# Moving half of the adjacency bit-packing conversion from the Vector engine to GpSimd during the first attention pass of layer 0, with a conversion semaphore per half

A Trainium2 kernel in raw Bass, reviewed for correctness before it was run.

## The reference

~~~python
import numpy as np
import jax
import jax.numpy as jnp
def _softmax(x, axis=-1):
    return jax.nn.softmax(x, axis=axis)
def _gelu(x):
    return jax.nn.gelu(x, approximate=True)
def _silu(x):
    return jax.nn.silu(x)
def _sigmoid(x):
    return jax.nn.sigmoid(x)
def _layernorm(x, axis=-1, eps=1e-5):
    m = jnp.mean(x, axis=axis, keepdims=True)
    v = jnp.var(x, axis=axis, keepdims=True)
    return (x - m) / jnp.sqrt(v + eps)
def _scatter_add(tgt, idx, src, axis=0):
    return tgt.at[idx].add(src)
def _segment_sum(src, seg, n):
    return jax.ops.segment_sum(src, seg, n)
kernel_name = 'mk_adj_resnorm_d4_adj_256_a24c0c'
def setup_inputs(seed: int = 0):
    np.random.seed(seed)
    _w = jnp.asarray
    def _rec_inputs():
        import jax
        import jax.numpy as jnp
        _gk = jax.random.key(seed)
        x = -0.000929 + 1 * jax.random.normal(jax.random.fold_in(_gk, 1), (4096, 256), jnp.float32)
        _w = (1.0 + jnp.arange(4096, dtype=jnp.float32)) ** -0.5
        _w = _w / _w.mean()
        _pij = jnp.clip(0.0078125 * _w[:, None] * _w[None, :], 0.0, 1.0)
        _a = jax.random.uniform(jax.random.fold_in(_gk, 2), (4096, 4096)) < _pij
        adj = _a.astype(jnp.int32)
        return x, adj
    x, adj = _rec_inputs()
    def _L0_gnn_setup():
        import jax, jax.numpy as jnp
        import numpy as np
        N = 4096
        F_IN = 256
        H = 4
        DH = 64
        key = jax.random.key(seed)
        k1, k2, k3, k4 = jax.random.split(key, 4)
        x = jax.random.normal(k1, (N, F_IN), dtype=jnp.float32)
        adj = jax.random.randint(k2, (N, N), 0, 2, dtype=jnp.int32)
        lim_w = float(np.sqrt(6.0 / (F_IN + DH)))
        W = jax.random.uniform(k3, (H, F_IN, DH), jnp.float32, -lim_w, lim_w)
        lim_a = float(np.sqrt(6.0 / (2 * DH + 1)))
        a = jax.random.uniform(k4, (H, 2 * DH, 1), jnp.float32, -lim_a, lim_a)
        return {'x': x, 'adj': adj, 'W': W, 'a': a}
    _L0_gnn_all = _L0_gnn_setup()
    _L0_gnn_in = {k: v for k, v in _L0_gnn_all.items() if k in ('W', 'a', )}
    del _L0_gnn_all
    def _L1_gnn_setup():
        import jax, jax.numpy as jnp
        import numpy as np
        N, IN_F, H, D = (4096, 256, 4, 64)
        NEG_BIG = -9000000000000000.0
        key = jax.random.key(seed)
        k1, k2, k3, k4, k5 = jax.random.split(key, 5)
        x = jax.random.normal(k1, (N, IN_F), dtype=jnp.float32)
        adj = jax.random.randint(k2, (N, N), 0, 2, dtype=jnp.int32)
        lim_w = float(np.sqrt(6.0 / (IN_F + H * D)))
        W = jax.random.uniform(k3, (IN_F, H * D), minval=-lim_w, maxval=lim_w, dtype=jnp.float32)
        lim_a = float(np.sqrt(6.0 / (2 * D + 1)))
        a1 = jax.random.uniform(k4, (D,), minval=-lim_a, maxval=lim_a, dtype=jnp.float32)
        a2 = jax.random.uniform(k5, (D,), minval=-lim_a, maxval=lim_a, dtype=jnp.float32)
        return {'x': x, 'adj': adj, 'W': W, 'a1': a1, 'a2': a2}
    _L1_gnn_all = _L1_gnn_setup()
    _L1_gnn_in = {k: v for k, v in _L1_gnn_all.items() if k in ('W', 'a1', 'a2', )}
    del _L1_gnn_all
    def _L2_gnn_setup():
        import jax, jax.numpy as jnp
        import numpy as np
        N = 8192
        F_IN = 256
        F_OUT = 256
        S = 128
        D_INNER = 512
        def _ln(x, g, b, eps=1e-05):
            m = x.mean(-1, keepdims=True)
            v = ((x - m) ** 2).mean(-1, keepdims=True)
            return (x - m) / jnp.sqrt(v + eps) * g + b
        key = jax.random.key(seed)
        ks = jax.random.split(key, 20)
        s = 0.05
        d = {}
        d['h'] = jax.random.normal(ks[0], (N, F_IN), dtype=jnp.float32)
        d['adj'] = jax.random.randint(ks[1], (N, N), 0, 2, dtype=jnp.int32)
        d['W'] = jax.random.normal(ks[2], (F_IN, F_OUT), dtype=jnp.float32) * s
        d['a_src'] = jax.random.normal(ks[3], (F_OUT, 1), dtype=jnp.float32) * s
        d['a_dst'] = jax.random.normal(ks[4], (F_OUT, 1), dtype=jnp.float32) * s
        d['W_bcdt'] = jax.random.normal(ks[5], (F_OUT, 3 * S), dtype=jnp.float32) * s
        d['b_bcdt'] = jnp.zeros((3 * S,), jnp.float32)
        d['abp_w'] = jax.random.normal(ks[6], (S, F_OUT), dtype=jnp.float32) * s
        d['abp_b'] = jnp.zeros((F_OUT,), jnp.float32)
        d['cp_w'] = jax.random.normal(ks[7], (S, 1), dtype=jnp.float32) * s
        d['cp_b'] = jnp.zeros((1,), jnp.float32)
        d['W_hz'] = jax.random.normal(ks[8], (F_OUT, 2 * D_INNER), dtype=jnp.float32) * s
        d['b_hz'] = jnp.zeros((2 * D_INNER,), jnp.float32)
        d['out_w'] = jax.random.normal(ks[9], (D_INNER, F_OUT), dtype=jnp.float32) * s
        d['out_b'] = jnp.zeros((F_OUT,), jnp.float32)
        d['fe1_w'] = jax.random.normal(ks[10], (F_OUT, D_INNER), dtype=jnp.float32) * s
        d['fe1_b'] = jnp.zeros((D_INNER,), jnp.float32)
        d['fe_ln_g'] = jnp.ones((D_INNER,), jnp.float32)
        d['fe_ln_b'] = jnp.zeros((D_INNER,), jnp.float32)
        d['fe2_w'] = jax.random.normal(ks[11], (D_INNER, F_OUT), dtype=jnp.float32) * s
        d['fe2_b'] = jnp.zeros((F_OUT,), jnp.float32)
        d['A'] = jax.random.uniform(ks[12], (S,), minval=1.0, maxval=64.0, dtype=jnp.float32)
        d['D'] = jnp.ones((1,), jnp.float32)
        d['g1_w'] = jax.random.normal(ks[13], (2 * F_OUT, 2 * F_OUT), dtype=jnp.float32) * s
        d['g1_b'] = jnp.zeros((2 * F_OUT,), jnp.float32)
        d['g_ln_g'] = jnp.ones((2 * F_OUT,), jnp.float32)
        d['g_ln_b'] = jnp.zeros((2 * F_OUT,), jnp.float32)
        d['g2_w'] = jax.random.normal(ks[14], (2 * F_OUT, F_OUT), dtype=jnp.float32) * s
        d['g2_b'] = jnp.zeros((F_OUT,), jnp.float32)
        d['ln_g'] = jnp.ones((F_OUT,), jnp.float32)
        d['ln_b'] = jnp.zeros((F_OUT,), jnp.float32)
        return d
    _L2_gnn_all = _L2_gnn_setup()
    _L2_gnn_in = {k: v for k, v in _L2_gnn_all.items() if k in ('W', 'a_src', 'a_dst', 'W_bcdt', 'b_bcdt', 'abp_w', 'abp_b', 'cp_w', 'cp_b', 'W_hz', 'b_hz', 'out_w', 'out_b', 'fe1_w', 'fe1_b', 'fe_ln_g', 'fe_ln_b', 'fe2_w', 'fe2_b', 'A', 'D', 'g1_w', 'g1_b', 'g_ln_g', 'g_ln_b', 'g2_w', 'g2_b', 'ln_g', 'ln_b', )}
    del _L2_gnn_all
    def _L3_gnn_setup():
        import jax, jax.numpy as jnp
        import numpy as np
        N, D_IN, D_OUT = (10000, 256, 256)
        key = jax.random.key(seed)
        k1, k2, k3, k4 = jax.random.split(key, 4)
        def xavier(k, shape, gain=1.414):
            fan_in, fan_out = (shape[0], shape[1])
            bound = gain * np.sqrt(6.0 / (fan_in + fan_out))
            return jax.random.uniform(k, shape, jnp.float32, -bound, bound)
        return {'input': jax.random.normal(k1, (N, D_IN), jnp.float32), 'adj': jax.random.randint(k2, (N, N), 0, 2, jnp.int32), 'M': N, 'W': xavier(k3, (D_IN, D_OUT)), 'b': jnp.zeros((D_OUT,), jnp.float32), 'a': xavier(k4, (D_OUT, 1))}
    _L3_gnn_all = _L3_gnn_setup()
    _L3_gnn_in = {k: v for k, v in _L3_gnn_all.items() if k in ('W', 'b', 'a', )}
    del _L3_gnn_all
    return {
        "x": x,
        "adj": adj,
        "L0_gnn_W": _L0_gnn_in["W"],
        "L0_gnn_a": _L0_gnn_in["a"],
        "L1_gnn_W": _L1_gnn_in["W"],
        "L1_gnn_a1": _L1_gnn_in["a1"],
        "L1_gnn_a2": _L1_gnn_in["a2"],
        "L2_gnn_W": _L2_gnn_in["W"],
        "L2_gnn_a_src": _L2_gnn_in["a_src"],
        "L2_gnn_a_dst": _L2_gnn_in["a_dst"],
        "L2_gnn_W_bcdt": _L2_gnn_in["W_bcdt"],
        "L2_gnn_b_bcdt": _L2_gnn_in["b_bcdt"],
        "L2_gnn_abp_w": _L2_gnn_in["abp_w"],
        "L2_gnn_abp_b": _L2_gnn_in["abp_b"],
        "L2_gnn_cp_w": _L2_gnn_in["cp_w"],
        "L2_gnn_cp_b": _L2_gnn_in["cp_b"],
        "L2_gnn_W_hz": _L2_gnn_in["W_hz"],
        "L2_gnn_b_hz": _L2_gnn_in["b_hz"],
        "L2_gnn_out_w": _L2_gnn_in["out_w"],
        "L2_gnn_out_b": _L2_gnn_in["out_b"],
        "L2_gnn_fe1_w": _L2_gnn_in["fe1_w"],
        "L2_gnn_fe1_b": _L2_gnn_in["fe1_b"],
        "L2_gnn_fe_ln_g": _L2_gnn_in["fe_ln_g"],
        "L2_gnn_fe_ln_b": _L2_gnn_in["fe_ln_b"],
        "L2_gnn_fe2_w": _L2_gnn_in["fe2_w"],
        "L2_gnn_fe2_b": _L2_gnn_in["fe2_b"],
        "L2_gnn_A": _L2_gnn_in["A"],
        "L2_gnn_D": _L2_gnn_in["D"],
        "L2_gnn_g1_w": _L2_gnn_in["g1_w"],
        "L2_gnn_g1_b": _L2_gnn_in["g1_b"],
        "L2_gnn_g_ln_g": _L2_gnn_in["g_ln_g"],
        "L2_gnn_g_ln_b": _L2_gnn_in["g_ln_b"],
        "L2_gnn_g2_w": _L2_gnn_in["g2_w"],
        "L2_gnn_g2_b": _L2_gnn_in["g2_b"],
        "L2_gnn_ln_g": _L2_gnn_in["ln_g"],
        "L2_gnn_ln_b": _L2_gnn_in["ln_b"],
        "L3_gnn_W": _L3_gnn_in["W"],
        "L3_gnn_b": _L3_gnn_in["b"],
        "L3_gnn_a": _L3_gnn_in["a"],
    }
def reference(x, adj, L0_gnn_W, L0_gnn_a, L1_gnn_W, L1_gnn_a1, L1_gnn_a2, L2_gnn_W, L2_gnn_a_src, L2_gnn_a_dst, L2_gnn_W_bcdt, L2_gnn_b_bcdt, L2_gnn_abp_w, L2_gnn_abp_b, L2_gnn_cp_w, L2_gnn_cp_b, L2_gnn_W_hz, L2_gnn_b_hz, L2_gnn_out_w, L2_gnn_out_b, L2_gnn_fe1_w, L2_gnn_fe1_b, L2_gnn_fe_ln_g, L2_gnn_fe_ln_b, L2_gnn_fe2_w, L2_gnn_fe2_b, L2_gnn_A, L2_gnn_D, L2_gnn_g1_w, L2_gnn_g1_b, L2_gnn_g_ln_g, L2_gnn_g_ln_b, L2_gnn_g2_w, L2_gnn_g2_b, L2_gnn_ln_g, L2_gnn_ln_b, L3_gnn_W, L3_gnn_b, L3_gnn_a):
    import jax
    import jax.numpy as jnp
    def _L0_gnn_ref(x, adj, W, a):
        import jax, jax.numpy as jnp
        import numpy as np
        N = 4096
        F_IN = 256
        H = 4
        DH = 64
        h = jnp.einsum('nf,hfd->hnd', x, W)
        a1 = a[:, :DH, 0]
        a2 = a[:, DH:, 0]
        s_src = jnp.einsum('hnd,hd->hn', h, a1)
        s_dst = jnp.einsum('hnd,hd->hn', h, a2)
        e = jax.nn.leaky_relu(s_src[:, :, None] + s_dst[:, None, :], 0.01)
        e = jnp.where(adj[None, :, :] == 0, -jnp.inf, e)
        alpha = jax.nn.softmax(e, axis=-1)
        out = jnp.einsum('hij,hjd->hid', alpha, h)
        out = out.transpose(1, 0, 2).reshape(N, H * DH)
        return jax.nn.elu(out)
    def _L1_gnn_ref(x, adj, W, a1, a2):
        import jax, jax.numpy as jnp
        import numpy as np
        N, IN_F, H, D = (4096, 256, 4, 64)
        NEG_BIG = -9000000000000000.0
        n = x.shape[0]
        h = (x @ W).reshape(n, H, D)
        si = jnp.einsum('nhd,d->nh', h, a1)
        sj = jnp.einsum('nhd,d->nh', h, a2)
        e = jax.nn.leaky_relu(si[:, None, :] + sj[None, :, :], negative_slope=0.2)
        e = jnp.where(adj[:, :, None] > 0, e, NEG_BIG)
        att = jax.nn.softmax(e, axis=1)
        out = jnp.einsum('ijh,jhd->ihd', att, h)
        return out.reshape(n, H * D)
    def _L2_gnn_ref(h, adj, W, a_src, a_dst, W_bcdt, b_bcdt, abp_w, abp_b, cp_w, cp_b, W_hz, b_hz, out_w, out_b, fe1_w, fe1_b, fe_ln_g, fe_ln_b, fe2_w, fe2_b, A, D, g1_w, g1_b, g_ln_g, g_ln_b, g2_w, g2_b, ln_g, ln_b):
        import jax, jax.numpy as jnp
        import numpy as np
        N = 8192
        F_IN = 256
        F_OUT = 256
        S = 128
        D_INNER = 512
        def _ln(x, g, b, eps=1e-05):
            m = x.mean(-1, keepdims=True)
            v = ((x - m) ** 2).mean(-1, keepdims=True)
            return (x - m) / jnp.sqrt(v + eps) * g + b
        Wh = h @ W
        e = Wh @ a_src + (Wh @ a_dst).T
        e = jnp.where(e > 0, e, 0.2 * e)
        e = jnp.where(adj > 0, e, jnp.float32(-9000000000000000.0))
        attn = jax.nn.softmax(e, axis=1)
        h_attn = attn @ Wh
        h_enh = jax.nn.silu(_ln(Wh @ fe1_w + fe1_b, fe_ln_g, fe_ln_b)) @ fe2_w + fe2_b
        BCdt = Wh @ W_bcdt + b_bcdt
        B, C, dt = jnp.split(BCdt, 3, axis=1)
        Asm = jax.nn.softmax(dt + A[None, :], axis=1)
        ab = Asm * B @ abp_w + abp_b
        hs = Wh * ab
        hz = hs @ W_hz + b_hz
        h_part, z = jnp.split(hz, 2, axis=1)
        hs = (h_part * jax.nn.silu(z) + h_part * D) @ out_w + out_b
        c_proj = C @ cp_w + cp_b
        hs = hs * (1.0 + c_proj)
        comb = jnp.concatenate([h_attn, hs], axis=1)
        g = jax.nn.sigmoid(jax.nn.silu(_ln(comb @ g1_w + g1_b, g_ln_g, g_ln_b)) @ g2_w + g2_b)
        fused = g * h_attn + (1.0 - g) * hs + h_enh
        return _ln(fused, ln_g, ln_b)
    def _L3_gnn_ref(input, adj, M, W, b, a):
        import jax, jax.numpy as jnp
        import numpy as np
        N, D_IN, D_OUT = (10000, 256, 256)
        h = jnp.tanh(input @ W + b)
        inp = input @ W
        e = (h @ a)[:, 0]
        valid = jnp.sum(h, axis=1) != 0
        mask = (adj[:M] > 0) & valid[None, :]
        neg = jnp.asarray(-1e+30, h.dtype)
        scores = jnp.where(mask, e[None, :], neg)
        m = jnp.max(scores, axis=1, keepdims=True)
        w = jnp.where(mask, jnp.exp(scores - m), 0.0)
        denom = jnp.sum(w, axis=1, keepdims=True)
        att = w / jnp.maximum(denom, 1e-30)
        return att @ inp
    x = _layernorm(x + _L0_gnn_ref(x, adj, L0_gnn_W, L0_gnn_a), axis=-1)
    x = _layernorm(x + _L1_gnn_ref(x, adj, L1_gnn_W, L1_gnn_a1, L1_gnn_a2), axis=-1)
    x = _layernorm(x + _L2_gnn_ref(x, adj, L2_gnn_W, L2_gnn_a_src, L2_gnn_a_dst, L2_gnn_W_bcdt, L2_gnn_b_bcdt, L2_gnn_abp_w, L2_gnn_abp_b, L2_gnn_cp_w, L2_gnn_cp_b, L2_gnn_W_hz, L2_gnn_b_hz, L2_gnn_out_w, L2_gnn_out_b, L2_gnn_fe1_w, L2_gnn_fe1_b, L2_gnn_fe_ln_g, L2_gnn_fe_ln_b, L2_gnn_fe2_w, L2_gnn_fe2_b, L2_gnn_A, L2_gnn_D, L2_gnn_g1_w, L2_gnn_g1_b, L2_gnn_g_ln_g, L2_gnn_g_ln_b, L2_gnn_g2_w, L2_gnn_g2_b, L2_gnn_ln_g, L2_gnn_ln_b), axis=-1)
    x = _layernorm(x + _L3_gnn_ref(x, adj, 4096, L3_gnn_W, L3_gnn_b, L3_gnn_a), axis=-1)
    return x
_drawn_inputs = setup_inputs
def setup_inputs(seed=0):
    import zlib
    import numpy as np
    out = dict(_drawn_inputs(seed))
    spreads = {'L2_gnn_b_bcdt': (0.0, 0.8),
     'L2_gnn_abp_b': (0.0, 0.1),
     'L2_gnn_b_hz': (0.0, 0.1),
     'L2_gnn_out_b': (0.0, 0.1),
     'L2_gnn_fe1_b': (0.0, 0.1),
     'L2_gnn_fe_ln_g': (1.0, 0.2),
     'L2_gnn_fe_ln_b': (0.0, 0.1),
     'L2_gnn_fe2_b': (0.0, 0.1),
     'L2_gnn_g1_b': (0.0, 0.379),
     'L2_gnn_g_ln_g': (1.0, 0.6),
     'L2_gnn_g_ln_b': (0.0, 0.8),
     'L2_gnn_g2_b': (0.0, 0.8),
     'L2_gnn_ln_g': (1.0, 0.2),
     'L2_gnn_ln_b': (0.0, 0.1),
     'L3_gnn_b': (0.0, 0.407)}
    factors = {'L2_gnn_a_src': 4.372, 'L2_gnn_abp_w': 8.0, 'L2_gnn_A': 8.0}
    for name, (base, spread) in spreads.items():
        noise = np.random.default_rng([zlib.crc32(name.encode()), seed]).standard_normal(out[name].shape)
        drawn = base * np.exp(spread * noise) if base else spread * noise
        out[name] = jnp.asarray(drawn.astype(out[name].dtype))
    for name, factor in factors.items():
        out[name] = (out[name] * factor).astype(out[name].dtype)
    return out
~~~

## The kernel before

This version passed the check below.

Parts that the change does not touch are left out, as marked.

~~~python
from contextlib import ExitStack
import concourse.bass as bass
from concourse import mybir
ds = bass.ds
ALU = mybir.AluOpType
ACT = mybir.ActivationFunctionType
AX = mybir.AxisListType
RMAX = bass.bass_isa.ReduceOp.max
F32 = mybir.dt.float32
BF16 = mybir.dt.bfloat16
FP8 = mybir.dt.float8e4
U8 = mybir.dt.uint8
U32 = mybir.dt.uint32
I32 = mybir.dt.int32
P = 128
N = 4096
F = 256
T = N // P
QT = 4
QUADS = T // QT
H = 4
D = F // H
C = D + 1
PARTS = 3
KW = PARTS * C
GT = 4
GI = GT * P
NG = N // GI
BITS = 8
Q = T // BITS
WORDS = GI // 4
ONE = 0x40404040
BIG = 2.0 ** 60
SLOPES = (0.01, 0.2, 0.2)
EPS = 1e-5
CHUNK = 8
FIRST_CHUNKS = T // CHUNK
POOL_CHUNKS = {0: 3, 1: 3, 3: 1}
UNITS = NG * BITS
PACKED_FIRST = QUADS
PACKING = (T - PACKED_FIRST) // GT
DI = 512
SD = 128
ET = 2
EI = ET * P
EG = T // ET
CREDIT = 2
NORM_LINKS = {1: 4, 2: 2, 3: 1, 4: 2}
TURN = {0: 0, 1: 1, 3: 2}
# ... lines 50 to 54 left out
UP, DOWN = 2.0 ** 80, 2.0 ** -80
ROW_CAP, COL_CAP = 90.0, 70.0
VW = F + 1
class Chain:
    def __init__(self, sem):
        self.sem, self.start, self.local, self.base = sem, 0, 0, 0
    def enter(self, i, per):
        self.base, self.per, self.local = self.start + i * per, per, 0
    def settle(self):
        self.start += self.local
        self.base, self.local = self.start, 0
    def leave(self, trips):
        assert self.local == self.per, (self.local, self.per)
        self.start += trips * self.per
# ... lines 69 to 72 left out
def gnn_kernel(nc, A, out, last_layer=3):
    with ExitStack() as ctx:
        def sb(name, shape, dt=F32):
            return ctx.enter_context(nc.sbuf_tensor(name, shape, dt))
        def sem(name):
            return ctx.enter_context(nc.semaphore(name))
# ... lines 79 to 102 left out
        quot = sb("quot", [P, 3, GT, C])
        vtmp_pool = sb("vtmp_pool", [P, 2, CHUNK, C])
        vtmp_dve = rings[:, 0:CHUNK * 2 * C].bitcast(F32).rearrange("p (a n c) -> p a n c", a=2, c=C)
        prod = neg[:, :].rearrange("p s q w -> p (s q w)").bitcast(F32)[:, 0:2 * F].rearrange("p (s f) -> p s f", s=2)
# ... lines 107 to 111 left out
        powers = sb("powers", [P, BITS, P], BF16)
        adj_in = arena[:, 0:4096].bitcast(I32).rearrange("p (s n) -> p s n", s=2)
        adj_bf = arena[:, 4096:6144].bitcast(BF16).rearrange("p (s n) -> p s n", s=2)
        packed_bytes = packed[:, :, :].bitcast(U8)
        vroom = values[:, :, :, :].rearrange("p s t c -> p (s t c)").bitcast(F32)
# ... lines 117 to 125 left out
        xT = xT.rearrange("p (t k n) -> p t k n", t=QT, k=2)
        proom = vtmp_pool[:, :, :, :].rearrange("p a n c -> p (a n c)")
        class Room:
            def __init__(self, view):
# ... lines 130 to 162 left out
        room = Room(proom)
        ba, c_prod, est, base = room.take(ET, SD), room.take(SD), room.take(3, ET, 16), room.take(ET, F)
        wide_g = Room(sums[:, :, :, :, :].rearrange("p a t k c -> p (a t k c)")).take(ET, DI)
        wide_g_tanh = [powers[:, :, :].bitcast(F32).rearrange("p k n -> p (k n)")[:, 0:DI],
                       quot[:, :, :, :].rearrange("p a t c -> p (a t c)")[:, 0:DI]]
        ecol = sb("ecol", [P, 32])
        inv2 = sb("inv2", [P, 2, GT])
        f2, q2 = cmul[:, 0, 0, :], cmul[:, 1, 0, :]
        c_abp, c_hz, c_hz_half = ecol[:, 0:2], ecol[:, 2:10], ecol[:, 10:14]
        c_d, c_cp, top_dt, sum_dt, inv_dt, one_c = (ecol[:, i:i + 1] for i in (14, 15, 16, 18, 20, 22))
        c_d_twice = ecol[:, 28:29]
        attn_dram = nc.dram_tensor("attn_dram", [N, F], F32)[:, :]
        bank = [ctx.enter_context(nc.psum_tensor(f"bank{i}", [P, 512], F32)) for i in range(8)]
        src_dram = [nc.dram_tensor(f"src_dram{l}", [H * T, P], F32)[:, :] for l in range(3)]
        s_x = sem("x_loaded")
        s_w = sem("weights_loaded")
        s_wfix = sem("weights_fixed")
        s_adj = [sem("adj_loaded0"), sem("adj_loaded1")]
        s_adjbf = sem("adj_is_bf16")
        s_packmm = sem("pack_matmul")
        s_packed = sem("packed_stored")
        s_const = sem("constants_made")
        s_dve = sem("dve_chain")
        s_pool = sem("pool_chain")
        s_elumin = sem("elu_min")
        s_eluexp = sem("elu_exp")
        s_var = sem("variance_made")
        s_rstd = sem("rstd_made")
        s_xmade = sem("x_made")
        s_xkept = sem("x_kept")
        s_xtps = sem("xt_in_psum")
        s_xt = sem("xt_made")
        s_hps = sem("h_in_psum")
        s_h = sem("h_made")
        s_tanhin = sem("tanh_in_made")
        s_tanh = sem("tanh_made")
        s_srcps = sem("src_in_psum")
# ... lines 200 to 206 left out
        s_vfirst = sem("dve_values_made")
        s_vals = sem("values_made")
        s_srow = [sem("srow_loaded0"), sem("srow_loaded1")]
        s_above = sem("above_made")
# ... lines 211 to 246 left out
        SUMS = NG * H + 1
        @block.sync
        def _(sp):
# ... lines 250 to 257 left out
                    for s in range(2):
                        for hd in range(H):
                            load_vector(avec[:, s, hd * D:(hd + 1) * D], A["L0_gnn_a"][hd, s * D:(s + 1) * D, 0])
                    return
                sp.dma_start(weights[:, :, 0:F], A[f"L{l}_gnn_W"].rearrange("(k p) f -> p k f", p=P))\
                    .then_inc(s_w, 16)
                if l == 1:
                    for s, name in enumerate(("L1_gnn_a1", "L1_gnn_a2")):
                        for hd in range(H):
                            load_vector(avec[:, s, hd * D:(hd + 1) * D], A[name])
                elif l == 2:
                    load_vector(avec[:, 0, :], A["L2_gnn_a_src"][:, 0])
                    load_vector(avec[:, 1, :], A["L2_gnn_a_dst"][:, 0])
                else:
                    load_vector(avec[:, 0, :], A["L3_gnn_a"][:, 0])
                    load_vector(bvec[:, :], A["L3_gnn_b"])
            def load_adj(t):
                for half in range(2):
                    sp.wait_ge(s_adjbf, t * 2 + (half - 1))
                    sp.dma_start(adj_in[:, half, :], A["adj"][ds(t * P, P), half * 2048:(half + 1) * 2048])\
                        .then_inc(s_adj[half], 16)
            def score_rows(l):
                sp.wait_ge(s_src, l + 1)
                sp.dma_start(src_dram[l], srcT[:, :]).then_inc(s_srcst, 16)
                sp.wait_ge(s_srcst, 16 * (l + 1))
                flat = src_dram[l].rearrange("a b -> (a b)")
                def load(slot, grp):
                    sp.dma_start(srow[:, slot, :], flat[ds(grp * GI, GI)].partition_broadcast(P))\
                        .then_inc(s_srow[slot], 16)
                def load_next(gg, slot):
                    sp.wait_ge(s_above, (gg * 2 + (l * H * NG + slot - 1)) * BITS)
                    load(slot, gg * 2 + slot)
                if l == 2:
                    load(0, 0)
                    load(1, 1)
                    return load
                first = 0
                if l == 0:
                    load(0, 0)
                    load(1, 1)
                    with sp.Fori(0, PACKING // 2) as gg:
                        for slot in range(2):
                            for i in range(GT):
                                load_adj(gg * (2 * GT) + (PACKED_FIRST + slot * GT + i))
                            load_next(gg + 1, slot)
                    first = 1 + PACKING // 2
                with sp.Fori(first, H * NG // 2) as gg:
                    for slot in range(2):
# ... lines 306 to 343 left out
            load_weights(0)
            for half in range(2):
                sp.dma_start(adj_in[:, half, :], A["adj"][0:P, half * 2048:(half + 1) * 2048])\
                    .then_inc(s_adj[half], 16)
            with sp.Fori(1, PACKED_FIRST) as t:
                load_adj(t)
            for l in range(4):
# ... lines 351 to 364 left out
        loaded_weights = [16 * 10, 16 * 19, 16 * 22, 16 * 25]
        def value_parts(eng, chain, vtmp, kind, j0, n, p, slot):
            big, rest = vtmp[:, 0, 0:n, :], vtmp[:, 1, 0:n, :]
            e = emul[:, kind, ds(p, 1), ds(j0, n)].rearrange("p a n -> p n a")
            part = [values[:, slot, ds(j0, n), kind * KW + i * C:kind * KW + (i + 1) * C] for i in range(PARTS)]
            eng.tensor_copy(big[:, :, D:C], e)
            eng.tensor_tensor(big[:, :, 0:D], h[:, ds(j0, n), ds(p * D, D)],
# ... lines 372 to 384 left out
        VALUE_LINKS = 4
        @block.gpsimd
        def _(pool):
# ... lines 388 to 398 left out
            for k in range(BITS):
                last = pool.tensor_scalar(powers[:, k, :], ident[:, :], float(2 ** k), None, ALU.mult)
            last.then_inc(s_const, 1)
            chain.settle()
            def make_rstd(l, q):
                pool.wait_ge(s_var, q + ((l - 1) * QUADS + 1))
                pool.nop(nofuse=True)
                pool.tensor_scalar(lnst[:, :, 8:9], lnst[:, :, 7:8], EPS, None, ALU.add).then_inc(s_pool, 1)
                pool.wait_ge(s_pool, chain.next())
                pool.tensor_tensor(lnst[:, :, 9:10], lnst[:, :, 8:9],
                                   minus_half.unsqueeze(2).to_broadcast([P, QT, 1]), ALU.pow)\
                    .then_inc(s_rstd, 1)
            def rstd_of_quads(l):
                with pool.Fori(0, QUADS) as q:
                    chain.enter(q, 1)
                    make_rstd(l, q)
                chain.leave(QUADS)
            def stage_x():
                pool.wait_ge(s_x, 16)
                with pool.Fori(0, QUADS) as q:
                    pool.wait_ge(s_xtps, q * 2 + 1)
                    pool.nop(nofuse=True)
                    pool.tensor_copy(xs, x[:, ds(q * QT, QT), :]).then_inc(s_xmade, QT)
            def global_max(l):
                n = H if l < 2 else 1
                pool.wait_ge(s_pmax, l + 1)
                pool.partition_all_reduce(smax[:, 1, 0:n], smax[:, 0, 0:n], P, RMAX).then_inc(s_max, 1)
            def first_values(l):
                if l < 3:
                    pool.wait_ge(s_exps, l + 1)
                else:
                    pool.wait_ge(s_emul, 1)
                with pool.Fori(0, POOL_CHUNKS[l]) as c:
                    chain.enter(c, VALUE_LINKS)
                    value_parts(pool, chain, vtmp_pool, 0, c * CHUNK, CHUNK, 0, 0).then_inc(s_vals, 1)
                chain.leave(POOL_CHUNKS[l])
            def quotient(l, p, g, par):
                pool.wait_ge(s_sums, p * NG + g + (TURN[l] * SUMS + 3))
                pool.nop(nofuse=True)
                dst = h[:, ds(g * GT, GT), ds(p * D, D)]
                if l < 3:
                    c = [cmul[:, s, ds(p, 1), ds(g * GT, GT)].rearrange("p a n -> p n a")
                         .to_broadcast([P, GT, C]) for s in range(2)]
                    pool.tensor_tensor(quot[:, 0], sums[:, par, :, 0, :], c[0], ALU.mult)
                    pool.tensor_tensor(quot[:, 1], sums[:, par, :, 1, :], c[1], ALU.mult)\
                        .then_inc(s_pool, 1)
                    pool.wait_ge(s_pool, chain.next())
                    pool.nop(nofuse=True)
                    pool.tensor_tensor(quot[:, 2], quot[:, 0], quot[:, 1], ALU.add).then_inc(s_pool, 1)
                    pool.wait_ge(s_pool, chain.next())
                    pool.nop(nofuse=True)
                    total, inverse = quot[:, 2], quot[:, 0, :, 0:1]
                    pool.tensor_tensor(inverse, total[:, :, D:C], minus_one, ALU.pow)\
                        .then_inc(s_pool, 1)
                    pool.wait_ge(s_pool, chain.next())
                    pool.nop(nofuse=True)
                else:
                    total, inverse = sums[:, par, :, 0, :], quot[:, 1, :, 0:1]
                    pool.tensor_scalar(quot[:, 0, :, 0:1], total[:, :, D:C],
                                       2e-38, None, ALU.max).then_inc(s_pool, 1)
                    pool.wait_ge(s_pool, chain.next())
                    pool.nop(nofuse=True)
                    pool.tensor_tensor(inverse, quot[:, 0, :, 0:1], minus_one, ALU.pow)\
                        .then_inc(s_pool, 1)
                    pool.wait_ge(s_pool, chain.next())
                    pool.nop(nofuse=True)
                done = pool.tensor_tensor(dst, total[:, :, 0:D],
                                          inverse.to_broadcast([P, GT, D]), ALU.mult)
                done.then_inc(s_quot, 1)
            def attention(l):
                kinds = 2 if l < 3 else 1
                per_group = VALUE_LINKS * kinds + (3 if l < 3 else 2)
                for p in range(H if l < 3 else H - 1):
                    links = per_group - (0 if p < H - 1 else VALUE_LINKS * kinds)
                    if p < H - 1:
                        pool.wait_ge(s_unit, p * UNITS + (CREDIT + TURN[l] * H * UNITS))
                    with pool.Fori(0, NG // 2) as gg:
                        for par in range(2):
                            g = gg * 2 + par
                            chain.enter(g, links)
                            if p < H - 1:
                                for kind in range(kinds):
                                    made = value_parts(pool, chain, vtmp_pool, kind, g * GT, GT, p + 1, 1 - p % 2)
                                made.then_inc(s_vals, 1)
                            quotient(l, p, g, par)
                    chain.leave(NG)
                if l < 3:
                    return
                quotient(3, H - 1, 0, 0)
                quotient(3, H - 1, 1, 1)
                make_rstd(4, 0)
                chain.settle()
                with pool.Fori(1, NG // 2) as gg:
                    chain.enter(gg - 1, 2 * (2 + 1))
                    for par in range(2):
                        quotient(3, H - 1, gg * 2 + par, par)
                        make_rstd(4, gg * 2 + (par - 1))
                chain.leave(NG // 2 - 1)
                make_rstd(4, QUADS - 1)
                chain.settle()
            def rstd(stats, waits, at, signal):
                pool.wait_ge(waits, at)
                pool.nop(nofuse=True)
                pool.tensor_scalar(stats[:, 8:9], stats[:, 7:8], EPS, None, ALU.add).then_inc(s_pool, 1)
                pool.wait_ge(s_pool, chain.next())
                pool.nop(nofuse=True)
                pool.tensor_tensor(stats[:, 9:10], stats[:, 8:9], minus_half, ALU.pow).then_inc(signal, 1)
            def dense2():
# ... lines 507 to 549 left out
                with pool.Fori(1, EG) as i:
                    chain.enter(i - 1, 2 * ET + 2 * ET + 2 + 3 * ET)
                    step(i, True, True)
                chain.leave(EG - 1)
                step(EG, False, True)
                chain.settle()
# ... lines 556 to 571 left out
        def _(act):
            def dense(l, q):
                for half in range(2):
                    act.wait_ge(s_xtps, q * 2 + (l * 2 * QUADS + half + 2))
                    act.activation(xT[:, 2 * half:2 * half + 2].rearrange("p t k n -> p (t k n)"), bank[half][:, :],
                                   ACT.Copy).then_inc(s_xt, 1)
                if l > 0:
# ... lines 579 to 736 left out
        def _(pe):
            def dense(l, q):
                for half in range(2):
                    for i in (2 * half, 2 * half + 1):
                        pe.wait_ge(s_xmade, q * QT + (l * T + i + 1))
                        for k in range(2):
                            last = pe.transpose(bank[half][:, (i % 2 * 2 + k) * P:(i % 2 * 2 + k + 1) * P],
                                                xs[:, i, k * P:(k + 1) * P], ident[:, :])
                    last.then_inc(s_xtps, 1)
                pe.wait_ge(s_h, q * QT + (l * T + 1))
                width = F + 2 * H if l < 3 else F
                for i in range(QT):
                    pe.wait_ge(s_xt, q * 2 + (l * 2 * QUADS + i // 2 + 1))
                    for k in range(2):
                        last = pe.matmul(bank[2 + i][:, 0:width], xT[:, i, k, :], weights[:, k, 0:width],
                                         start=(k == 0), stop=(k == 1))
                    last.then_inc(s_hps, 1)
            def pack(t):
                for half in range(2):
                    pe.wait_ge(s_adjbf, t * 2 + half + 1)
                    pe.wait_ge(s_packed, t * 2 + (half + 1))
                    pe.nop(nofuse=True)
                    for q in range(2):
                        for k in range(BITS):
                            j = q * BITS + k
                            last = pe.matmul(bank[6 + half][:, q * P:(q + 1) * P],
                                             adj_bf[:, half, j * P:(j + 1) * P], powers[:, k, :],
                                             start=(k == 0), stop=(k == BITS - 1))
                    last.then_inc(s_packmm, 1)
            def src_rows(l):
                pe.wait_ge(s_h, T * (l + 1) + 1)
                pe.transpose(bank[4][:, 0:P], scores[:, 0:H, :].rearrange("p h t -> p (h t)"), ident[:, :])\
                    .then_inc(s_srcps, 1)
            def group(l, slot, par, at, packing=None):
                for k in range(BITS):
                    pe.wait_ge(s_sides, at * BITS + (TURN[l] * H * UNITS + k + 1 + CREDIT))
                    pe.nop(nofuse=True)
                    for q in range(Q):
                        v = values[:, slot, q * BITS + k, :]
                        first, final = (k == 0 and q == 0), (k == BITS - 1 and q == Q - 1)
                        for it in range(GT):
                            acc = bank[GT * par + it]
# ... lines 779 to 787 left out
                    last.then_inc(s_unit, 1)
                    if packing is not None and k % 2 == 0:
                        pack(packing + k // 2)
            def one_pass(l, slot, p):
                pe.wait_ge(s_vals, p * NG + (values_before(l) + POOL_CHUNKS[l]))
                pe.nop(nofuse=True)
                with pe.Fori(0, NG // 2) as gg:
# ... lines 795 to 798 left out
            def attention(l):
                pe.wait_ge(s_vfirst, first_values_until(l))
                if l > 0:
# ... lines 802 to 804 left out
                    return
                pe.wait_ge(s_vals, POOL_CHUNKS[0])
                for begin, end in ((0, PACKING), (PACKING, NG)):
                    with pe.Fori(begin, end) as g:
                        pe.wait_ge(s_sums, g + 2)
                        pe.nop(nofuse=True)
                        group(0, 0, 0, g, g * GT + PACKED_FIRST if begin == 0 else None)
                pe.wait_ge(s_sums, NG + 2)
                for p in range(1, H):
                    one_pass(0, p % 2, p)
            def attention2():
                with pe.Fori(0, NG // 2) as gg:
                    for par in range(2):
                        pe.wait_ge(s2_out, gg * 2 + (par - 1 + CREDIT))
                        pe.nop(nofuse=True)
                        for k in range(BITS):
                            pe.wait_ge(s2_w, gg * (2 * BITS) + (par * BITS + k + 1))
                            pe.nop(nofuse=True)
                            for q in range(Q):
                                for it in range(GT):
                                    last = pe.matmul(bank[GT * par + it][:, 0:VW],
                                                     w2[:, k % 2, q, it * P:(it + 1) * P], v2[:, q, k, :],
                                                     start=(k == 0 and q == 0), stop=(k == BITS - 1 and q == Q - 1))
                            last.then_inc(s2_unit, 1)
            def dense2():
# ... lines 830 to 834 left out
                def rows(m, t):
                    return [m[:, k, t * P:(t + 1) * P] for k in range(m.shape[1])]
                def blocks(m, a=None, b=None):
                    return [m[:, k, a:b] for k in range(m.shape[1])]
                def transposes(t, sources):
# ... lines 840 to 925 left out
            pe.wait_ge(s_x, 16)
            for i, signal in enumerate((s_unit, s_unit, s_packmm, s_packmm, s_xtps, s2_unit, s2_unit)):
                pe.transpose(bank[i][:, 0:P], ident[:, :], ident[:, :]).then_inc(signal, 1)
            for l in range(last_layer + 1):
# ... lines 930 to 945 left out
        def _(dve):
# ... lines 947 to 949 left out
                for k in range(2):
                    for s in range(2):
                        if l < 3:
                            product = prod[:, s, :]
                            dve.tensor_tensor(product, weights[:, k, 0:F], avec[:, s, :], ALU.mult).then_inc(s_dve, 1)
                            dve.wait_ge(s_dve, chain.next())
                            col = F + s * H
                            if l < 2:
                                dve.tensor_reduce(weights[:, k, col:col + H],
                                                  product.rearrange("p (h d) -> p h d", h=H), AX.X, ALU.add)\
                                    .then_inc(s_dve, 1)
                                dve.wait_ge(s_dve, chain.next())
                            else:
                                dve.tensor_reduce(weights[:, k, col:col + 1], product,
                                                  AX.X, ALU.add).then_inc(s_dve, 1)
                                dve.wait_ge(s_dve, chain.next())
                chain.settle()
                dve.memset(credits[:, 8 + l:9 + l], 0.0).then_inc(s_wfix, 1)
            def convert(t):
                for half in range(2):
                    dve.wait_ge(s_adj[half], (t + 1) * 16)
                    dve.wait_ge(s_packmm, t * 2 + (half + 1))
                    dve.tensor_scalar(adj_bf[:, half, :], adj_in[:, half, :], 0, None, ALU.is_gt)\
                        .then_inc(s_adjbf, 1)
            def store_packed(t):
                for half in range(2):
                    dve.wait_ge(s_packmm, t * 2 + (half + 1 + CREDIT))
                    dve.tensor_copy(packed_bytes[:, 2 * half:2 * half + 2, ds(t * P, P)],
                                    bank[6 + half][:, 0:2 * P].rearrange("p (q n) -> p q n", q=2))\
                        .then_inc(s_packed, 1)
            def pack(t):
                convert(t)
                store_packed(t)
            def norm_first(l, q):
                if l == 1:
                    dve.tensor_scalar(low, h[:, ds(q * QT, QT), :], 0.0, None, ALU.min).then_inc(s_elumin, 1)
            def norm_stats(l, q):
                xq, hq = (m[:, ds(q * QT, QT), :] for m in (x, h))
                if l == 1:
                    dve.wait_ge(s_eluexp, q + 1)
                    dve.tensor_tensor(low, hq, low, ALU.subtract).then_inc(s_dve, 1)
                    dve.wait_ge(s_dve, chain.next())
# ... lines 992 to 1009 left out
            def normalize(l, q):
                if l <= last_layer:
                    dve.wait_ge(s_xtps, q * 2 + (l * 2 * QUADS + 1))
                    if isinstance(q, int) and q == 0:
                        if l > 1:
                            dve.wait_ge(s_xkept, (l - 1) * QUADS)
# ... lines 1016 to 1023 left out
            def between(l):
                norm_first(l, 0)
                norm_stats(l, 0)
                if l == 3:
# ... lines 1028 to 1030 left out
                    with dve.Fori(2, QUADS) as q:
                        chain.enter(q - 2, NORM_LINKS[l] + 2)
                        normalize(l, q - 1)
                        tanh_in(q - 2)
                        norm_stats(l, q)
                        tanh_scores(q - 2)
                    chain.leave(QUADS - 2)
                    normalize(l, QUADS - 1)
                    for q in (QUADS - 2, QUADS - 1):
# ... lines 1040 to 1044 left out
                with dve.Fori(1, QUADS) as q:
                    chain.enter(q - 1, NORM_LINKS[l])
                    norm_first(l, q)
                    normalize(l, q - 1)
                    norm_stats(l, q)
                chain.leave(QUADS - 1)
                normalize(l, QUADS - 1)
            def tanh_in(q):
# ... lines 1053 to 1061 left out
            def rest_of_first_values(l):
                with dve.Fori(POOL_CHUNKS[l], FIRST_CHUNKS) as c:
                    chain.enter(c - POOL_CHUNKS[l], VALUE_LINKS)
                    value_parts(dve, chain, vtmp_dve, 0, c * CHUNK, CHUNK, 0, 0).then_inc(s_vfirst, 1)
                chain.leave(FIRST_CHUNKS - POOL_CHUNKS[l])
                dve.wait_ge(s_vfirst, first_values_until(l))
            def stats2():
# ... lines 1069 to 1071 left out
                dve.nop(nofuse=True)
                dve.tensor_scalar(emul[:, 0, 0, :], scores[:, H, :], smax[:, 1, 0:1], None, ALU.subtract)\
                    .then_inc(s_dve, 1)
                dve.wait_ge(s_dve, chain.next())
# ... lines 1076 to 1103 left out
            def attention2():
                for g in range(NG):
                    par = g % 2
                    for k in range(BITS):
# ... lines 1108 to 1124 left out
                        last.then_inc(s2_w, 1)
                        if k == 1 and g > 0:
                            invert2(g - 1, 1 - par)
                        if k == 3 and g + 1 < NG:
                            shift_row(g + 1, 1 - par)
                        if k == 5 and g + 1 < NG:
                            square_row(g + 1, 1 - par)
                invert2(NG - 1, 1)
                chain.settle()
            def stats(l):
# ... lines 1135 to 1142 left out
                if l == 3:
                    shifted.then_inc(s_shift, 1)
                    dve.tensor_scalar(zrow[:, 0, 0, :], scores[:, 0, :], 0.0, None, ALU.not_equal).then_inc(s_dve, 1)
                    dve.wait_ge(s_dve, chain.next())
                    dve.wait_ge(s_exps, 4)
# ... lines 1148 to 1158 left out
                dve.wait_ge(s_dve, chain.next())
                dve.tensor_scalar(az, z, SLOPES[l], None, ALU.mult).then_inc(s_dve, 1)
                dve.wait_ge(s_dve, chain.next())
                dve.tensor_tensor(m, z, az, ALU.max).then_inc(s_dve, 1)
                dve.wait_ge(s_dve, chain.next())
                dve.tensor_tensor(cmul[:, 0], z, m, ALU.subtract)
                dve.tensor_tensor(cmul[:, 1], az, m, ALU.subtract)
                dve.tensor_scalar(kscores[:, :, :], dst, BIG, None, ALU.mult).then_inc(s_shift, 1)
                chain.settle()
                dve.wait_ge(s_exps, l + 1)
                with dve.Fori(0, FIRST_CHUNKS) as c:
                    chain.enter(c, VALUE_LINKS + 1)
                    value_parts(dve, chain, vtmp_dve, 1, c * CHUNK, CHUNK, 0, 0).then_inc(s_dve, 1)
                    dve.wait_ge(s_dve, chain.next())
                chain.leave(FIRST_CHUNKS)
                rest_of_first_values(l)
            def evacuate(l, half, slot, count):
                kinds = 2 if l < 3 else 1
                dve.wait_ge(s_unit, count * BITS + (TURN[l] * H * UNITS + CREDIT))
                dve.wait_ge(s_quot, count + (TURN[l] * H * NG + CREDIT - 1))
                for it in range(GT):
                    parts = bank[GT * half + it][:, 0:kinds * KW].rearrange("p (k a c) -> p k c a", k=kinds, a=PARTS)
                    last = dve.tensor_reduce(sums[:, slot, it, 0:kinds, :], parts, AX.X, ALU.add)
                last.then_inc(s_sums, 1)
            LINKS = {0: 2 * BITS, 1: 2 * BITS, 3: 0}
# ... lines 1184 to 1206 left out
            def group(l, g, gg, par, banks_before, packing=None, norm=None):
                if norm is None:
                    chain.enter(g, LINKS[l])
                else:
                    chain.enter(norm, 2)
                for k in range(BITS):
                    unit = g * BITS + (TURN[l] * H * UNITS + k)
                    r = k % 2
                    shift = (6 - k, ALU.logical_shift_left) if k <= 6 else (1, ALU.logical_shift_right)
                    words = packed[:, :, ds(gg * (2 * WORDS) + par * WORDS, WORDS)]
                    if l == 3:
                        dve.wait_ge(s_unit, unit - 1 + CREDIT)
                        dve.tensor_scalar(edge[:, r], words, shift[0], ONE, shift[1], ALU.bitwise_and)\
                            .then_inc(s_sides, 1)
                    else:
                        dve.tensor_scalar(edge[:, r], words, shift[0], ONE, shift[1], ALU.bitwise_and)\
                            .then_inc(s_dve, 1)
                        dve.wait_ge(s_dve, chain.next())
                        dve.wait_ge(s_above, unit + 1)
                        dve.wait_ge(s_unit, unit - 1 + CREDIT)
                        dve.tensor_tensor(pos[:, r], edge[:, r], above[:, r].bitcast(U32), ALU.bitwise_and)\
                            .then_inc(s_dve, 1)
                        dve.wait_ge(s_dve, chain.next())
                        dve.tensor_tensor(neg[:, r], edge[:, r], pos[:, r], ALU.bitwise_xor).then_inc(s_sides, 1)
                    if k == (1 if packing is None else 0) and banks_before is not None:
                        evacuate(l, banks_before, 1 - par, g)
                    if packing is not None and k % 2 == 0:
                        convert(packing + k // 2)
                    if packing is not None and k % 2 == 1:
                        store_packed(packing + k // 2)
                    if norm is not None:
                        output_norm(norm, k)
            def one_pass(l, p, first=0):
                with dve.Fori(first, NG // 2) as gg:
                    for par in range(2):
                        group(l, p * NG + gg * 2 + par, gg, par, 1 - par)
            def attention(l):
                if l == 0:
                    for begin, end in ((0, PACKING // 2), (PACKING // 2, NG // 2)):
                        with dve.Fori(begin, end) as gg:
                            for par in range(2):
                                group(0, gg * 2 + par, gg, par, 0,
                                      gg * (2 * GT) + (PACKED_FIRST + par * GT) if begin == 0 else None)
                    evacuate(0, 0, 1, NG)
                    group(0, NG, 0, 0, None)
                    group(0, NG + 1, 0, 1, 0)
                    one_pass(0, 1, 1)
# ... lines 1254 to 1258 left out
                else:
# ... lines 1260 to 1264 left out
                    with dve.Fori(1, NG // 2) as gg:
                        for par in range(2):
                            group(3, gg * 2 + (last_pass + par), gg, par, 1 - par, norm=gg * 2 + (par - 2))
                    chain.leave(NG - 2)
                    evacuate(3, 1, 1, H * NG)
                    for q in (QUADS - 2, QUADS - 1):
# ... lines 1271 to 1274 left out
                if LINKS[l]:
                    chain.leave(H * NG)
                evacuate(l, 1, 1, H * NG)
            def dense2():
# ... lines 1279 to 1283 left out
                dve.wait_ge(s_dve, chain.next())
                dve.tensor_scalar(ecol[:, 24:25], c_cp, 1.0, None, ALU.add).then_inc(s_dve, 1)
                dve.wait_ge(s_dve, chain.next())
                dve.tensor_scalar(c_d_twice, c_d, 2.0, None, ALU.mult)
                dve.tensor_scalar(c_hz_half, c_hz[:, 4:8], 0.5, None, ALU.mult).then_inc(E.ready, 1)
                chain.settle()
                def both(name):
# ... lines 1291 to 1323 left out
                def step(i, new, old):
# ... lines 1325 to 1374 left out
                    if new:
# ... lines 1376 to 1382 left out
                        for t in range(ET):
                            last = dve.tensor_scalar(hs2[:, t, :], hs2[:, t, :], ecol[:, 22 + t:23 + t], None,
                                                     ALU.mult)
                        last.then_inc(E.hs2, 1)
# ... lines 1387 to 1400 left out
                with dve.Fori(1, EG) as i:
                    chain.enter(i - 1, 10 * ET + 5)
                    step(i, True, True)
                chain.leave(EG - 1)
                step(EG, False, True)
                chain.settle()
# ... lines 1407 to 1436 left out
def kernel(**inputs):
# ... lines 1438 to 1443 left out
    for name, a in inputs.items():
        a = _np.ascontiguousarray(a)
        arrays[f"in_{name}_dram"] = a
        args[name] = nc.dram_tensor(f"in_{name}_dram", a.shape, _mybir.dt.from_np(a.dtype),
                                    kind="ExternalInput").ap()
    out = nc.dram_tensor("out_0_dram", (N, F), F32, kind="ExternalOutput").ap()
    gnn_kernel(nc, args, out)
# ... lines 1451 to 1453 left out
~~~

## The change

During the first pass of layer 0 the Vector engine makes the edge masks, evacuates the sums and turns adjacency tiles 8 to 31 into bf16 for packing. The change gives the second half of each of these tiles to GpSimd, which spreads the four conversions of a group around its value making and its quotient. `s_adjbf` becomes one semaphore per half, so that the loads, the packing matmuls and the two converting engines each follow their own half. The aim is to shorten the Vector engine's work in the packing groups.

~~~diff
--- before.py
+++ after.py
@@ -177,9 +177,9 @@
         s_x = sem("x_loaded")
         s_w = sem("weights_loaded")
         s_wfix = sem("weights_fixed")
         s_adj = [sem("adj_loaded0"), sem("adj_loaded1")]
-        s_adjbf = sem("adj_is_bf16")
+        s_adjbf = [sem("adj_is_bf16_0"), sem("adj_is_bf16_1")]
         s_packmm = sem("pack_matmul")
         s_packed = sem("packed_stored")
         s_const = sem("constants_made")
         s_dve = sem("dve_chain")
@@ -272,9 +272,9 @@
                     load_vector(avec[:, 0, :], A["L3_gnn_a"][:, 0])
                     load_vector(bvec[:, :], A["L3_gnn_b"])
             def load_adj(t):
                 for half in range(2):
-                    sp.wait_ge(s_adjbf, t * 2 + (half - 1))
+                    sp.wait_ge(s_adjbf[half], t)
                     sp.dma_start(adj_in[:, half, :], A["adj"][ds(t * P, P), half * 2048:(half + 1) * 2048])\
                         .then_inc(s_adj[half], 16)
             def score_rows(l):
                 sp.wait_ge(s_src, l + 1)
@@ -431,8 +431,13 @@
                 with pool.Fori(0, POOL_CHUNKS[l]) as c:
                     chain.enter(c, VALUE_LINKS)
                     value_parts(pool, chain, vtmp_pool, 0, c * CHUNK, CHUNK, 0, 0).then_inc(s_vals, 1)
                 chain.leave(POOL_CHUNKS[l])
+            def convert(t):
+                pool.wait_ge(s_adj[1], (t + 1) * 16)
+                pool.wait_ge(s_packmm, t * 2 + 2)
+                pool.nop(nofuse=True)
+                pool.tensor_scalar(adj_bf[:, 1, :], adj_in[:, 1, :], 0, None, ALU.is_gt).then_inc(s_adjbf[1], 1)
             def quotient(l, p, g, par):
                 pool.wait_ge(s_sums, p * NG + g + (TURN[l] * SUMS + 3))
                 pool.nop(nofuse=True)
                 dst = h[:, ds(g * GT, GT), ds(p * D, D)]
@@ -471,8 +476,33 @@
                 for p in range(H if l < 3 else H - 1):
                     links = per_group - (0 if p < H - 1 else VALUE_LINKS * kinds)
                     if p < H - 1:
                         pool.wait_ge(s_unit, p * UNITS + (CREDIT + TURN[l] * H * UNITS))
+                    if l == 0 and p == 0:
+                        with pool.Fori(0, PACKING // 2) as gg:
+                            for par in range(2):
+                                g = gg * 2 + par
+                                t = gg * (2 * GT) + (PACKED_FIRST + par * GT)
+                                chain.enter(g, links)
+                                convert(t)
+                                for kind in range(kinds):
+                                    made = value_parts(pool, chain, vtmp_pool, kind, g * GT, GT, 1, 1)
+                                    if kind == 0:
+                                        convert(t + 1)
+                                made.then_inc(s_vals, 1)
+                                convert(t + 2)
+                                quotient(0, 0, g, par)
+                                convert(t + 3)
+                        with pool.Fori(PACKING // 2, NG // 2) as gg:
+                            for par in range(2):
+                                g = gg * 2 + par
+                                chain.enter(g, links)
+                                for kind in range(kinds):
+                                    made = value_parts(pool, chain, vtmp_pool, kind, g * GT, GT, 1, 1)
+                                made.then_inc(s_vals, 1)
+                                quotient(0, 0, g, par)
+                        chain.leave(NG)
+                        continue
                     with pool.Fori(0, NG // 2) as gg:
                         for par in range(2):
                             g = gg * 2 + par
                             chain.enter(g, links)
@@ -752,9 +782,9 @@
                                          start=(k == 0), stop=(k == 1))
                     last.then_inc(s_hps, 1)
             def pack(t):
                 for half in range(2):
-                    pe.wait_ge(s_adjbf, t * 2 + half + 1)
+                    pe.wait_ge(s_adjbf[half], t + 1)
                     pe.wait_ge(s_packed, t * 2 + (half + 1))
                     pe.nop(nofuse=True)
                     for q in range(2):
                         for k in range(BITS):
@@ -964,14 +994,14 @@
                                                   AX.X, ALU.add).then_inc(s_dve, 1)
                                 dve.wait_ge(s_dve, chain.next())
                 chain.settle()
                 dve.memset(credits[:, 8 + l:9 + l], 0.0).then_inc(s_wfix, 1)
-            def convert(t):
-                for half in range(2):
+            def convert(t, halves=(0, 1)):
+                for half in halves:
                     dve.wait_ge(s_adj[half], (t + 1) * 16)
                     dve.wait_ge(s_packmm, t * 2 + (half + 1))
                     dve.tensor_scalar(adj_bf[:, half, :], adj_in[:, half, :], 0, None, ALU.is_gt)\
-                        .then_inc(s_adjbf, 1)
+                        .then_inc(s_adjbf[half], 1)
             def store_packed(t):
                 for half in range(2):
                     dve.wait_ge(s_packmm, t * 2 + (half + 1 + CREDIT))
                     dve.tensor_copy(packed_bytes[:, 2 * half:2 * half + 2, ds(t * P, P)],
@@ -1230,9 +1260,9 @@
                         dve.tensor_tensor(neg[:, r], edge[:, r], pos[:, r], ALU.bitwise_xor).then_inc(s_sides, 1)
                     if k == (1 if packing is None else 0) and banks_before is not None:
                         evacuate(l, banks_before, 1 - par, g)
                     if packing is not None and k % 2 == 0:
-                        convert(packing + k // 2)
+                        convert(packing + k // 2, (0,))
                     if packing is not None and k % 2 == 1:
                         store_packed(packing + k // 2)
                     if norm is not None:
                         output_norm(norm, k)
~~~

## The check

The check is the build for the chip, then a run in the instruction-level simulator with its race detector on. The run must end, and the outputs must be finite and agree with the reference within bounds. The ways it can end:

A. it passes
B. a data race: two accesses to the same memory (SBUF, PSUM or DRAM) that nothing orders, a PSUM bank conflict among them
C. a semaphore race: a wait that different increments can meet, or an increment or clear that is not ordered with a wait and can change what the wait sees
D. deadlock or hang: instructions wait on each other for ever, whether the build finds the cycle, the simulator stops, or the run times out
E. NaN or inf turns up in an output or on the way
F. wrong values: finite, but they differ from the reference by more than the check allows
G. a read of memory that was never written or still holds another tile's data, or an access out of bounds
H. the build refuses the kernel: no space, an operand or instruction that the hardware rules do not allow, or a check of the builder such as low-precision accumulation
I. the chip stops the program with an error

## The review, before the run

**Semaphore split.** `s_adjbf[half]` counts one per tile. The load of tile t waits `s_adjbf[half] >= t`, so tile t-1 of that half has been converted. `pack(t)` waits `t + 1`. Both equal the old combined counts (`2t+half-1`, `2t+half+1`). Safe.

**Two writers of `s_adjbf[1]`.** The Vector engine makes increments 1 to 8 and GpSimd the rest. GpSimd's first conversion (t=8) waits `s_packmm >= 18`, which is 2 credits plus 16 packs. Those packs had waited for `s_adjbf[1] >= 8`, so the two sets of increments are ordered.

**`adj_in[:, 1]`.** The DMA for tile t follows conversion t-1, and the read follows `s_adj[1] >= (t+1)*16`. At most one DMA is in flight per semaphore. Safe.

**`adj_bf[:, 1]`.** The write waits `s_packmm >= 2t+2`, so `pack(t-1)` half 1 has read the old tile. TensorE reads after `s_adjbf[1] >= t+1`. No data race seen.

**Chain counts.** The conversion takes no chain link, so a group still uses 4·2+3 = 11 and `chain.leave(NG)` holds. Slot 1 and p+1 = 1 match the old expressions for p = 0. The operation and dtypes are those the Vector engine used.

**Order on GpSimd against TensorE: the place of least trust.** For group g let t0 = 8+4g. GpSimd issues convert(t0), values kind 0, convert(t0+1), values kind 1, convert(t0+2), `quotient(0, 0, g, par)`, then `convert(t + 3)`.

- `quotient` waits `s_sums >= g + 3`. The credit is 1: TensorE waits `g + 2` before group g, and the Vector engine makes one dummy evacuation in group 0. So `g + 3` means that group g itself has been evacuated, which is also what the data requires.
- Group g is evacuated in the Vector engine's group g+1, at k = 0 if that group packs too. That evacuation waits `s_unit >= (g+1)*8 + 2`, so all eight units of group g must be finished.
- TensorE's `group` calls `pack(packing + k // 2)` after each even k. At k = 6 that is `pack(t0+3)`, before unit 7. It waits `s_adjbf[1] >= t0+4`.
- That increment comes only from GpSimd's `convert(t + 3)`, which stands behind the quotient.

Numbers for g = 0:

- TensorE has done units 0 to 6 and is in `pack(11)`. Half 0 passes, because the Vector engine made `s_adjbf[0]` = 12. Half 1 waits for 12 and sees 11.
- GpSimd sits in `quotient(0,0,0,0)` waiting for `s_sums >= 3`. The value is 2 (credit plus dummy).
- The Vector engine is at k = 7 in `store_packed(11)`. Half 0 passes with `s_packmm` = 25; half 1 needs 26. It cannot reach group 1, where the evacuation would make `s_sums` = 3.

TensorE waits for GpSimd, GpSimd for the Vector engine, and the Vector engine for TensorE. No other increment can release any of them. Queue depth does not help, since each engine runs these waits in program order. The old code did not have the cycle: the Vector engine did both halves at k = 6 without depending on the quotient of the same group.

**Earlier conversions.** convert(t0) to convert(t0+2) depend only on earlier packs and loads, with no quotient of the same group in front, so the run does get as far as tile 11. SP's loads of tiles 8 to 11 come before its `load_next` wait, so they are not the blocker.

**Numerics.** The conversion gives the same 0/1 values; nothing changes there.

Chances: A 2%, B 2%, C 1%, D 92%, E 0%, F 1%, G 0%, H 2%, I 0%.

Forecast: D

## The result

The version deadlocked.

~~~text
DeadlockException: Deadlock detected!
simulate(): machine quiescent with 5 timeline(s) still parked — deadlock:
  core 0 I-10840: parked on SemWait { wait: SyncWait { sync_type: semaphore, id: 107, ant_name: Some("pack_matmul"), wait_mode: sem_ge_reg, wait_value: None, wait_reg: Some("DVE_tmp_10835") }, receive_overhead_ns: 11 }
  core 0 I-14220: parked on SemWait { wait: SyncWait { sync_type: semaphore, id: 106, ant_name: Some("adj_is_bf16_1"), wait_mode: sem_ge_reg, wait_value: None, wait_reg: Some("SP_tmp_176") }, receive_overhead_ns: 0 }
  core 0 I-3933: parked on SemWait { wait: SyncWait { sync_type: semaphore, id: 137, ant_name: Some("sides_made"), wait_mode: sem_ge_reg, wait_value: None, wait_reg: Some("Activation_tmp_3930") }, receive_overhead_ns: 4 }
  core 0 I-5581: parked on SemWait { wait: SyncWait { sync_type: semaphore, id: 106, ant_name: Some("adj_is_bf16_1"), wait_mode: sem_ge_reg, wait_value: None, wait_reg: Some("PE_tmp_5554") }, receive_overhead_ns: 12 }
  core 0 I-709: parked on SemWait { wait: SyncWait { sync_type: semaphore, id: 139, ant_name: Some("sums_made"), wait_mode: sem_ge_reg, wait_value: None, wait_reg: Some("Pool_tmp_706") }, receive_overhead_ns: 8 }
  Core 0: DVE waits for PE, PE waits for PL, PL waits for DVE.
  The program has branches, so an instruction said to be still to come may never run.
  Core 0: DVE is stuck at I-10840 (RegisterAlu, just before kernel.py:1007): pack_matmul (Sem107) is 25 and must be >= 26. PE I-5224 (Matmult, kernel.py:792) adds 1 on each pass of its loop, and PE is stuck in that loop at I-5581; 7 more instructions would add to it.
  Core 0: PE is stuck at I-5581 (RegisterAlu, just before kernel.py:792): adj_is_bf16_1 (Sem106) is 11 and must be >= 12. PL I-573 (TensorScalarPtr, kernel.py:439) adds 1 on each pass of its loop, and PL is stuck in that loop at I-709; 7 more instructions would add to it.
  Core 0: PL is stuck at I-709 (EventSemaphore, just before kernel.py:447): sums_made (Sem139) is 2 and must be >= 3. DVE I-10647 (TensorReduce, kernel.py:1211) adds 1 on each pass of its loop, and DVE is stuck in that loop at I-10840; 20 more instructions would add to it.
  Core 0: SP is stuck at I-14220 (FusedRegOps, just before kernel.py:277): adj_is_bf16_1 (Sem106) is 11 and must be >= 12. PL I-573 (TensorScalarPtr, kernel.py:439) adds 1 on each pass of its loop, and PL is stuck in that loop at I-709; 7 more instructions would add to it.
  ... the rest is left out
~~~

## The repair

A later version passed the same check. Against the failing version:

~~~diff
--- before.py
+++ after.py
@@ -484,20 +484,20 @@
                                 t = gg * (2 * GT) + (PACKED_FIRST + par * GT)
                                 chain.enter(g, links)
                                 convert(t)
                                 for kind in range(kinds):
                                     made = value_parts(pool, chain, vtmp_pool, kind, g * GT, GT, 1, 1)
                                     if kind == 0:
                                         convert(t + 1)
                                 made.then_inc(s_vals, 1)
                                 convert(t + 2)
+                                convert(t + 3)
                                 quotient(0, 0, g, par)
-                                convert(t + 3)
                         with pool.Fori(PACKING // 2, NG // 2) as gg:
                             for par in range(2):
                                 g = gg * 2 + par
                                 chain.enter(g, links)
                                 for kind in range(kinds):
                                     made = value_parts(pool, chain, vtmp_pool, kind, g * GT, GT, 1, 1)
                                 made.then_inc(s_vals, 1)
                                 quotient(0, 0, g, par)
                         chain.leave(NG)
~~~

## Why

**The fault.** In the new packing loop GpSimd issues `quotient(0, 0, g, par)` and only then `convert(t + 3)`. The quotient needs the whole group g to be finished. TensorE cannot finish group g without the tile that `convert(t + 3)` makes.

**Code order on each engine, group g = 0, t = 8.**

- GpSimd: `convert(t)`, values of kind 0, `convert(t + 1)`, values of kind 1, `convert(t + 2)`, the quotient, `convert(t + 3)`. The last one makes half 1 of tile 11.
- TensorE: after each even k, `pack(packing + k // 2)`. After unit 6 that is `pack(11)`, which stands before unit 7.
- Vector engine: at k = 6 `convert(11, (0,))`, at k = 7 `store_packed(11)`. The evacuation of group 0 comes later, at k = 0 of group 1.

**The arithmetic of the message.**

- `pack(11)` half 0 passes. `s_packmm` is then 2 credits + 22 for tiles 0 to 10 + 1 = 25. Half 1 waits for `s_adjbf[1]` to reach t + 1 = 12. Conversions 0 to 10 have made it 11. This is the TensorE line of the report.
- The missing increment stands behind the quotient, whose wait is `p * NG + g + (TURN[l] * SUMS + 3)` = 3. The report shows 2. The Vector engine's `evacuate` in its own group 0, with count 0, accounts for one. The other is a starting credit; the line that gives it is left out above.
- The third increment is the evacuation in the Vector engine's group 1. The Vector engine is held before that, in `store_packed(11)` half 1, by `t * 2 + (half + 1 + CREDIT)` = 26 against 25.

So TensorE waits for GpSimd, GpSimd for the Vector engine, and the Vector engine for TensorE, as the report says.

A second link closes the same ring. Had the Vector engine got past `store_packed(11)`, the evacuation in group 1 would wait for `s_unit >= 8 + 2`. That needs unit 7, which TensorE issues after `pack(11)`. Moving the store alone would therefore not have helped (not run).

**Bystanders.** SP is parked on the load of tile 12, half 1, which also needs `s_adjbf[1]` at 12. ScalarE waits for `sides_made`; its code is left out, but the Vector engine, which makes those increments, has stopped.

**The repair.** It moves one line: `convert(t + 3)` now comes before the quotient. For t = 8 that conversion waits for `s_adj[1]` at 192 and `s_packmm` at 24. The 24 are the 2 credits plus the packs of tiles 0 to 10, and `pack(10)` needs no conversion later than that of tile 10. Nothing in it depends on the sums of group 0. `pack(11)` can then run, the store and unit 7 follow, the evacuation makes `s_sums` 3, and the quotient goes through.

The next group's first conversion still stands behind this quotient. That is harmless, because the Vector engine evacuates at k = 0, before `store_packed` of that tile at k = 1, and all packs of group g are done by then.

This is a cure: the ring is cut and the later version passed the same check. The split of `s_adjbf`, the `halves` argument and the body of GpSimd's `convert` are unchanged in the repair, so none of them has to change to cure it.

**Not settled.** The runs do not show whether the change makes the kernel faster.

## On a chip

It would hang on a chip too, because the three waits depend on one another in program order and no timing can release them; this rests on the kernel's code, and no chip run is shown. The Trainium skill, "Debugging Trainium Hangs", lists an unsatisfiable set of semaphore waits as a cause of a hang, which the runtime reports as a timeout (`NRT_TIMEOUT` or status 1204).

## The review in hindsight

The review named the cause and chose the right letter. Two steps decided it.

The first worked out what the wait of `quotient` means: `s_sums >= g + 3` is the evacuation of group g itself, which for a packing group the Vector engine does only in group g+1. The second placed `pack(t0+3)` on TensorE: "At k = 6 that is `pack(t0+3)`, before unit 7." With GpSimd's own order beside it, the increment that TensorE needs was seen to stand behind a wait for the end of TensorE's group.

The numbers it gave for g = 0 are those of the report: `s_adjbf[1]` 11 against 12, `s_sums` 2 against 3, `s_packmm` 25 against 26. It also traced the second link through `s_unit`, and compared with the old code, where the Vector engine made both halves without waiting for the quotient of the same group. No real flaw is found.

## What to carry to other kernels

When work moves from one engine to another, list what the new engine waits for ahead of it in program order, not only the waits of the moved instruction. Here the waits inside `convert(t + 3)` could have been met; the wait of the quotient in front of it could not. For each consumer inside a group, check that its producer is not placed behind a wait for the end of that same group.
